# A change to a kernel

A Trainium2 kernel in raw Bass. Each change is traced through the code before it is run; then its result is given, and at the end why.

## The inputs

The reference program's inputs, by name, type and shape:

~~~text
x: float32 [16, 512, 128]
adj: float32 [512, 512]
L0_gnn_Wg0: float32 [128, 128]
L0_gnn_bg0: float32 [128]
L0_gnn_Wg1: float32 [128, 128]
L0_gnn_bg1: float32 [128]
L0_gnn_Wih: float32 [4, 512, 128]
L0_gnn_Whh: float32 [4, 512, 128]
L0_gnn_bih: float32 [4, 512]
L0_gnn_bhh: float32 [4, 512]
L1_gnn_alpha_train: float32 [512]
L1_gnn_w: float32 [128, 128]
L1_gnn_d: float32 [128]
L1_gnn_fc_in_w: float32 [128, 128]
L1_gnn_fc_in_b: float32 [128]
L2_gnn_W1: float32 [128, 128]
L2_gnn_b1: float32 [128]
L2_gnn_W2: float32 [128, 128]
L2_gnn_b2: float32 [128]
L3_gnn_W_lin: float32 [128, 128]
L3_gnn_W_val: float32 [128, 128]
L3_gnn_a: float32 [4, 32]
L3_gnn_W_out: float32 [128, 128]
L3_gnn_src: int32 [256]
L3_gnn_dst: int32 [256]
~~~

## The kernel

This version passes the check below. Parts that the changes do not touch are left out, as marked.

~~~python
from contextlib import ExitStack
import concourse.bass as bass
from concourse import mybir
F32 = mybir.dt.float32
I32 = mybir.dt.int32
ALU = mybir.AluOpType
ACT = mybir.ActivationFunctionType
AX = mybir.AxisListType
ds = bass.ds
P = 128
N = 512
C = N // P
B = 16
D = 128
TINY = 1e-30
HOUSE = N - 2
class Link:
    def __init__(self, eng, sem, lag=0):
        self.eng, self.sem, self.lag, self.n = eng, sem, lag, 0
    def __call__(self, ins):
        self.n += 1
        ins.then_inc(self.sem, 1)
        if self.n > self.lag:
            self.eng.wait_ge(self.sem, self.n - self.lag)
    def start(self, ins):
        self.n += 1
        ins.then_inc(self.sem, 1)
    def wait(self, back=0):
        self.eng.wait_ge(self.sem, self.n - back)
    def flush(self):
        self.eng.wait_ge(self.sem, self.n)
    def now(self, ins):
        self.n += 1
        ins.then_inc(self.sem, 1)
        self.flush()
    def restart(self):
        self.eng.sem_clear(self.sem)
        self.n = 0
def magnitude(dve, out, x):
    return dve.scalar_tensor_tensor(out=out, in0=x, scalar=-1.0, in1=x, op0=ALU.mult, op1=ALU.max)
def take(eng, sem, n=1):
    eng.wait_ge(sem, n)
    eng.sem_inc(sem, -n)
def allocators(nc, ctx):
    def sb(name, shape, dt=F32):
        return ctx.enter_context(nc.sbuf_tensor(name, shape, dt))
    def ps(name, shape, dt=F32):
        return ctx.enter_context(nc.psum_tensor(name, shape, dt))
    def sem(name):
        return ctx.enter_context(nc.semaphore(name))
    return sb, ps, sem
def laplacian(nc, k, adj, x):
    with ExitStack() as ctx:
# ... lines 54 to 70 left out
        def _(sp):
            sp.dma_start(k.adj[:], adj.rearrange("(c p) m -> p c m", p=P)).then_inc(adj_loaded, 16)
            for c in range(C):
                sp.dma_start(k.x[:, c], x[:, c * P:(c + 1) * P, :].rearrange("b p d -> p b d")).then_inc(k.x_loaded, 16)
        @block.gpsimd
        def _(pool):
            link = Link(pool, pool_link)
            link(pool.memset(k.ones[:], 1.0))
            pool.affine_select(out=k.ident[:], in_=k.ones[:], compare_op=ALU.is_equal, fill=0.0, base=0,
                               pattern=[[-1, P]], channel_multiplier=1).then_inc(consts, 1)
            pool.iota(k.iota[:], pattern=[[1, N]], base=0, channel_multiplier=0,
                      allow_small_or_imprecise_dtypes=True).then_inc(consts, 1)
            pool.iota(k.node[:], pattern=[[P, C]], base=0, channel_multiplier=1,
                      allow_small_or_imprecise_dtypes=True).then_inc(consts, 1)
# ... lines 85 to 100 left out
        def _(act):
            act.wait_ge(deg_ready, 1)
            act.activation(sums[:, 5, :], sums[:, 4, :], ACT.Sqrt).then_inc(root_ready, 1)
        @block.vector
        def _(dve):
# ... lines 106 to 124 left out
            dve.wait_ge(root_ready, 1)
            link(dve.reciprocal(inv, root))
            link(dve.tensor_tensor(inv, inv, deg, ALU.mult))
            link(dve.tensor_tensor(root, root, inv, ALU.add))
            link(dve.tensor_scalar(root, root, 0.5, None, ALU.mult))
            link(dve.reciprocal(inv, root))
            link(dve.tensor_tensor(inv, inv, good, ALU.mult))
            for c in range(C):
# ... lines 133 to 144 left out
NB = 32
def tridiagonal(nc, k):
    with ExitStack() as ctx:
        sb, ps, sem = allocators(nc, ctx)
        BF16 = mybir.dt.bfloat16
        PARTS = 3
        A = sb("A", [P, C, N])
# ... lines 152 to 209 left out
        HALF = NB // 2
        def wv(c, h=NB):
            return vwv[:, c, 0:h, 1:3]
        def window(c, start):
            return vwv[:, c].rearrange("p j t -> p (j t)")[:, start:start + 4 * NB]
        def pairs(ap, h=NB):
            return ap[:, 0:2 * h].rearrange("p (j t) -> p j t", t=2)
        def steps_of(steps):
            return ((0, HALF, HALF), (HALF, steps - HALF, NB))
        def panels(eng, panel):
            for c0 in range(C):
                whole = P // NB - (c0 == C - 1)
                with eng.Fori(0, whole) as i:
                    panel(c0, i * NB + c0 * P, NB)
            panel(C - 1, N - NB, HOUSE - (N - NB))
        def flat(ap):
            return ap.rearrange("p c o -> p (c o)")
        @block.gpsimd
        def _(pool):
            link = Link(pool, pool_link)
            link(pool.memset(below[:], 1.0))
            link(pool.affine_select(out=first[:], in_=below[:], compare_op=ALU.is_equal, fill=0.0, base=-1,
                                    pattern=[[P, C], [-1, N]], channel_multiplier=1))
            pool.affine_select(out=below[:], in_=below[:], compare_op=ALU.is_gt, fill=0.0, base=0,
                               pattern=[[P, C], [-1, N]], channel_multiplier=1).then_inc(set_up, 1)
            for t, value in ((k.refl, 0.0), (k.tau, 0.0), (k.off, 0.0), (tiny, TINY)):
                pool.memset(t[:], value).then_inc(set_up, 1)
        @block.tensor
        def _(pe):
            def panel(c0, base, steps):
# ... lines 240 to 242 left out
                def norm_sums():
                    take(pe, xx_ready)
                    pe.matmul(totals[:, 0:2], k.ones[:], xx_sum[:], start=True, stop=True).then_inc(sums_ready, 1)
                for _, count, h in steps_of(steps):
                    with pe.Fori(0, count) as _:
                        take(pe, x_ready)
                        if c0 >= C // 2:
# ... lines 250 to 285 left out
        def _(act):
# ... lines 287 to 289 left out
            def panel(c0, base, steps):
                v = xezv[:, 3, c0:C]
                with act.Fori(0, steps) as j:
                    row = base + j
                    take(act, sums_ready)
                    act.activation(root[:], square, ACT.Sqrt, bias=tiny[:]).then_inc(root_ready, 1)
                    take(act, tau_ready)
                    act.copy(vwv[:, c0:C, ds(j, 1), 0:3:2].rearrange("p c o t -> p c (o t)"),
                             v.unsqueeze(2).broadcast_to([P, C - c0, 2])).then_inc(v_spread, 1)
                    link(act.activation(k.off[:, ds(row, 1)], nb, ACT.Copy, scale=-1.0))
                    link(act.copy(k.tau[:, ds(row, 1)], tau))
                    link(act.copy(k.refl[:, c0:C, ds(row, 1)], v.unsqueeze(2)))
                    act.nop().then_inc(v_kept, 1)
                    link.restart()
                take(act, turned_ready)
                act.copy(wv_t[:, c0 * P:N], change[:, 1, c0 * P:N]).then_inc(sides_ready, 1)
            panels(act, panel)
        @block.vector
        def _(dve):
# ... lines 309 to 311 left out
            link(dve.memset(xezv[:], 0.0))
            link.restart()
            def panel(c0, base, steps):
                n = C - c0
# ... lines 316 to 318 left out
                a_parts = [parts[:, i, c0:C, o:N] for i in range(PARTS)]
                def scaled(out, h, row):
                    return dve.tensor_tensor(out[:, c0:C, 0:2 * h].rearrange("p c (j t) -> p c j t", t=2),
                                             vwv[:, c0:C, 0:h, 0:2],
                                             pairs(row, h).unsqueeze(1).broadcast_to([P, n, h, 2]), ALU.mult)
                link.start(dve.memset(vwv[:], 0.0))
                link.start(dve.tensor_copy(e, flat(first[:, c0:C, ds(base, 1)])))
                link.start(dve.tensor_tensor(x, flat(A[:, c0:C, ds(base, 1)]), flat(below[:, c0:C, ds(base, 1)]), ALU.mult))
                link(dve.tensor_copy(a_parts[0], a))
                dve.nop().then_inc(grown, 1)
# ... lines 329 to 332 left out
                dve.nop().then_inc(panel_clear, 1)
                link.restart()
                def step(j, h):
                    row = base + j
                    link.start(dve.tensor_tensor(xx[:, :, c0:C], xezv[:, 0:2, c0:C],
                                                 xezv[:, 0:1, c0:C].broadcast_to([P, 2, n]), ALU.mult))
# ... lines 339 to 348 left out
                    link.start(dve.tensor_scalar(sgn, alpha, 0.0, 0.5, ALU.is_ge, ALU.subtract))
                    link(dve.reciprocal(q, root[:]))
                    link.start(dve.tensor_scalar(q, q, square, root[:], ALU.mult, ALU.add))
                    take(dve, coef_ready)
# ... lines 353 to 365 left out
                    link.wait(1)
                    link.start(dve.reciprocal(tau, half))
                    link.wait(1)
                    link.start(dve.tensor_reduce(corr[:, c0:C], prod[:, c0:C, 0:2 * h], AX.X, ALU.add))
# ... lines 370 to 374 left out
                    link.wait(3)
                    link.start(dve.tensor_tensor(ae[:, c0:C], flat(A[:, c0:C, ds(row + 1, 1)]), corr[:, c0:C], ALU.subtract))
                    link.wait(2)
                    link.start(dve.scalar_tensor_tensor(out=z, in0=v, scalar=tv1, in1=e, op0=ALU.mult, op1=ALU.subtract))
# ... lines 379 to 387 left out
                    link.start(dve.scalar_tensor_tensor(out=tp[:, c0:C], in0=p[:, c0:C], scalar=tau,
                                                        in1=flat(below[:, c0:C, ds(row, 1)]), op0=ALU.mult, op1=ALU.mult))
                    link(dve.tensor_copy(e, flat(first[:, c0:C, ds(row + 1, 1)])))
                    link.start(dve.scalar_tensor_tensor(out=base_x[:, c0:C], in0=tp[:, c0:C], scalar=v1, in1=ae[:, c0:C],
                                                        op0=ALU.mult, op1=ALU.subtract))
                    link(dve.scalar_tensor_tensor(out=tau_v[:, c0:C], in0=v, scalar=tau,
                                                  in1=flat(below[:, c0:C, ds(row + 1, 1)]), op0=ALU.mult, op1=ALU.mult))
                    link.start(dve.tensor_tensor(base_x[:, c0:C], base_x[:, c0:C], flat(below[:, c0:C, ds(row + 1, 1)]),
                                                 ALU.mult))
                    take(dve, v_spread)
# ... lines 398 to 402 left out
                    link.wait(1)
                    dve.scalar_tensor_tensor(out=vwv[:, c0:C, ds(j, 1), 1:2].rearrange("p c o t -> p (c o t)"), in0=v,
                                             scalar=hk, in1=tp[:, c0:C], op0=ALU.mult, op1=ALU.add).then_inc(grown, 1)
                    link.wait()
                    dve.nop().then_inc(x_ready, 1)
                for start, count, h in steps_of(steps):
                    unroll = 8 if count % 8 == 0 else 2
                    with dve.Fori(0, count // unroll) as j:
                        for u in range(unroll):
                            step(j * unroll + (start + u), h)
                        link.restart()
                take(dve, x_ready)
                take(dve, turned_ready)
                dve.tensor_copy(vw_t[:, o:N], change[:, 0, o:N]).then_inc(sides_ready, 1)
                for r in range(c0, C):
                    take(dve, change_ready)
                    link(dve.tensor_tensor(A[:, r, o:N], A[:, r, o:N], change[:, r, o:N], ALU.subtract))
                link.restart()
            panels(dve, panel)
            for c in range(C):
# ... lines 423 to 428 left out
ROUNDS = 4
CUTS = 15
BLOCK = 8
SPLITS = (N // 32, N // 16, N // 8, N // 4, N // 2)
def eigenvalues(nc, k):
    L = C * CUTS
    H = N // 2
    BF16 = mybir.dt.bfloat16
    EXPONENT, TOP = 0x7F800000, 0x7F000000
    with ExitStack() as ctx:
# ... lines 439 to 480 left out
        def _(pool):
            pool.nop().then_inc(poly_free, 2)
            with pool.Fori(0, (1 + ROUNDS) * H // BLOCK // 2) as _:
                for b in range(2):
                    take(pool, poly_full)
                    take(pool, prod_free)
                    pool.tensor_tensor(prod[:, b], poly[:, b, :, 1:BLOCK + 1, :], poly[:, b, :, 2:BLOCK + 2, :],
                                       ALU.mult).then_inc(prod_full, 1)
                    pool.drain().then_inc(poly_free, 1)
        @block.scalar
        def _(act):
            act.nop().then_inc(prod_free, 2)
            with act.Fori(0, (1 + ROUNDS) * H // BLOCK // 2) as _:
                for b in range(2):
                    take(act, prod_full)
                    take(act, sign_free)
                    act.activation(sign[:, b], prod[:, b], ACT.Sign).then_inc(sign_full, 1)
                    act.drain().then_inc(prod_free, 1)
        @block.tensor
        def _(pe):
            pe.nop().then_inc(sign_free, 2)
            pe.wait_ge(set_up, 2)
            def sweep():
                take(pe, total_clear)
                pe.matmul(total[:], identb[:], zero[:], start=True, stop=True, skip_group_check=True)
                with pe.Fori(0, H // BLOCK // 2) as _:
                    for b in range(2):
                        take(pe, sign_full)
                        for way in range(2):
                            last = pe.matmul(total[:], identb[:], sign[:, b, way].rearrange("p s l -> p (s l)"),
                                             start=False, stop=True, skip_group_check=True)
                        last.then_inc(sign_free, 1)
                pe.drain().then_inc(total_ready, 1)
# ... lines 514 to 519 left out
            last.then_inc(all_passed_ready, 1)
            with pe.Fori(0, ROUNDS) as _:
                sweep()
        @block.vector
        def _(dve):
# ... lines 525 to 529 left out
            link(dve.memset(off2[:], 0.0))
            for way, src in ((0, k.off[:, 0:H - 1]), (1, k.off[:, H:N - 1][:, ::-1])):
                link(dve.scalar_tensor_tensor(out=off2[:, way, 1:H], in0=src, scalar=-1.0, in1=src,
                                              op0=ALU.mult, op1=ALU.mult))
            link(magnitude(dve, span[:], k.diag[:]))
# ... lines 535 to 550 left out
            take(dve, poly_free)
            link.restart()
            pair = Link(dve, dve_link, lag=1)
            def sweep():
                link(dve.memset(poly[:, 0, :, 0, :], 0.0))
                link(dve.memset(poly[:, 0, :, 1, :], 1.0))
                link.restart()
                with dve.Fori(0, H // BLOCK // 4) as i:
                    for turn in range(4):
                        b = turn % 2
                        for s in range(BLOCK):
                            row = i * (4 * BLOCK) + (turn * BLOCK + s)
                            last = s == BLOCK - 1
                            for way in range(2):
                                pair(dve.scalar_tensor_tensor(out=term[:, way, :], in0=flat, scalar=rows[:, way, ds(row, 1)],
                                                              in1=poly[:, b, way, s + 1, :], op0=ALU.subtract, op1=ALU.mult))
                            if last:
                                pair(dve.tensor_scalar(size2[:], poly[:, b, :, s:s + 2, :].bitcast(I32), EXPONENT, None,
                                                       ALU.bitwise_and))
                            for way in range(2):
                                pair(dve.scalar_tensor_tensor(out=poly[:, b, way, s + 2, :], in0=poly[:, b, way, s, :],
                                                              scalar=off2[:, way, ds(row, 1)], in1=term[:, way, :],
                                                              op0=ALU.mult, op1=ALU.subtract))
                                if last and way == 0:
                                    pair(dve.tensor_tensor(size[:], size2[:, :, 0, :], size2[:, :, 1, :], ALU.max))
                                elif last:
                                    pair(dve.tensor_scalar(size[:], size[:], -1.0, float(TOP), ALU.mult, ALU.add))
                        pair.flush()
                        dve.nop().then_inc(poly_full, 1)
                        newest = poly[:, b, :, BLOCK:BLOCK + 2, :]
                        take(dve, poly_free)
                        pair.now(dve.tensor_tensor(poly[:, 1 - b, :, 0:2, :], newest,
                                                   size[:].bitcast(F32).unsqueeze(2).broadcast_to([P, 2, 2, L]), ALU.mult))
                    pair.restart()
                p0, p1, r0, r1 = (poly[:, 0, way, s, :] for way in range(2) for s in range(2))
                e = k.off[:, H - 1:H]
                m = [meet[:, j, :] for j in range(4)]
# ... lines 588 to 601 left out
            sweep()
            link.restart()
            for l in range(L):
                pair(dve.scalar_tensor_tensor(out=passed[:, l % 2, :], in0=need_row[:], scalar=count[:, l:l + 1],
                                              in1=passed[:, l % 2, :], op0=ALU.is_le, op1=ALU.add))
            pair.flush()
            dve.nop().then_inc(passed_ready, 1)
            take(dve, all_passed_ready)
            pair.now(dve.scalar_tensor_tensor(out=k.lam[:], in0=all_passed[:], scalar=width[:], in1=k.lam[:],
                                              op0=ALU.mult, op1=ALU.add))
            pair.restart()
            with dve.Fori(0, ROUNDS) as _:
                link(dve.tensor_scalar(width[:], width[:], 1.0 / (CUTS + 1), None, ALU.mult))
                link(dve.tensor_scalar(steps[:], k.iota[:, 1:CUTS + 1], width[:], None, ALU.mult))
                link(dve.tensor_tensor(cut[:], steps[:].unsqueeze(1).broadcast_to([P, C, CUTS]),
                                       k.lam[:].unsqueeze(2).broadcast_to([P, C, CUTS]), ALU.add))
                link.restart()
                sweep()
                link(dve.tensor_tensor(fewer[:], count[:].rearrange("p (g j) -> p g j", g=C),
                                       need[:].unsqueeze(2).broadcast_to([P, C, CUTS]), ALU.is_ge))
                link(dve.tensor_reduce(moved[:], fewer[:], AX.X, ALU.add))
                link(dve.scalar_tensor_tensor(out=k.lam[:], in0=moved[:], scalar=width[:], in1=k.lam[:],
                                              op0=ALU.mult, op1=ALU.add))
                link.restart()
            link(dve.tensor_scalar(width[:], width[:], 0.5, None, ALU.mult))
            link(dve.tensor_scalar(k.lam[:], k.lam[:], width[:], None, ALU.add))
STEPS = 8
def diffusion_terms(nc, k):
    dt = 1.0 / STEPS
    from math import comb
    with ExitStack() as ctx:
# ... lines 633 to 636 left out
        W = sb("W", [P, D])
# ... lines 638 to 640 left out
        S, q, M = k.S, k.M, k.M
# ... lines 642 to 657 left out
                link(dve.tensor_tensor(S[:, c, here], S[:, c, here], keep[:, here], ALU.add))
            link(dve.tensor_scalar(dcol[:], k.cols[:, 34:35], 0.0, 1.0, ALU.max, ALU.min))
            link(dve.tensor_scalar(scaled[:], k.sq_t[:, 0, :], dcol[:], dt, ALU.mult, ALU.mult))
            link(dve.tensor_copy(power[:, 0, :], k.ident[:]))
            ready.append(link.n)
            dve.wait_ge(pe_done, 1)
            link(dve.tensor_copy(W[:], bank[:, 0, 0:D]))
            link(dve.tensor_copy(power[:, 1, :], W[:]))
            ready.append(link.n)
            for j in range(2, STEPS + 1):
                dve.wait_ge(pe_done, j)
                link(dve.tensor_copy(power[:, j, :], bank[:, j % 2, 0:D]))
                ready.append(link.n)
            for i in range(STEPS + 1):
                link(dve.tensor_scalar(pi[:, i, :], power[:, STEPS - i, :], float(comb(STEPS, i)), None, ALU.mult))
            link(dve.memset(q[:], 0.0))
            for n in range(STEPS):
                for i in range(STEPS - n):
                    link(dve.scalar_tensor_tensor(out=q[:, i, :], in0=power[:, n, :], scalar=dt * comb(n + i, i),
                                                  in1=q[:, i, :], op0=ALU.mult, op1=ALU.add))
            ready.append(link.n)
            dve.wait_ge(pe_done, STEPS + 1)
            for i in range(STEPS + 1):
                link(dve.tensor_tensor(M[:, i, :], bank[:, 2 + i // 4, (i % 4) * D:(i % 4 + 1) * D], q[:, i, :], ALU.add))
                link(dve.tensor_copy(k.r[:, i, :], bank[0:1, 5 + i // 4, (i % 4) * D:(i % 4 + 1) * D]))
            link(dve.tensor_tensor(M[:, 0, :], M[:, 0, :], k.ident[:], ALU.add))
        @block.scalar
        def _(act):
            act.activation(half[:], k.alpha[:], ACT.Sigmoid).then_inc(sig, 1)
        @block.tensor
        def _(pe):
            pe.wait_ge(dve_link, ready[1])
            pe.matmul(bank[:, 0, 0:D], k.sq_t[:, 0, :], scaled[:], start=True, stop=True).then_inc(pe_done, 1)
            for j in range(2, STEPS + 1):
                pe.wait_ge(dve_link, ready[j])
                pe.matmul(bank[:, j % 2, 0:D], W[:], power[:, j - 1, :], start=True, stop=True).then_inc(pe_done, 1)
            pe.wait_ge(dve_link, ready[STEPS + 2])
            for i in range(STEPS + 1):
                pe.matmul(bank[:, 2 + i // 4, (i % 4) * D:(i % 4 + 1) * D], k.w[:, 4, :], pi[:, i, :], start=True, stop=True)
                last = pe.matmul(bank[0:1, 5 + i // 4, (i % 4) * D:(i % 4 + 1) * D], k.cols[:, 33:34], pi[:, i, :],
                                 start=True, stop=True)
            last.then_inc(pe_done, 1)
def vectors_and_diffusion(nc, k):
    with ExitStack() as ctx:
        sb, ps, sem = allocators(nc, ctx)
        acc = sb("horner", [P, 2, C, 8, D])
        bias = sb("horner_bias", [P, 2, C, D])
        bank = ps("horner_ps", [P, 8, N])
        full = sem("horner_full")
        free = sem("horner_free")
        bias_used = sem("horner_bias_used")
        piv = sb("piv", [P, N, 2, C])
        sq = sb("sq", [P, N, 2])
        rec = sb("rec", [P, 2, C])
        gam, mask = k.adj, k.u
        low = sb("low", [P, C])
        norm = sb("norm", [P, C])
        root = sb("vroot", [P, C])
        s = sb("s", [P, 24, C])
        one = sb("one", [P, 16])
        root_ready = sem("vroot_ready")
        norm_ready = sem("norm_ready")
        top_ready = sem("top_ready")
        tops_ready = sem("tops_ready")
        dve_link = sem("vec_dve_link")
        block = ctx.enter_context(nc.Block())
        @block.gpsimd
        def _(pool):
            pool.wait_ge(top_ready, 1)
            pool.partition_all_reduce(one[:, 1:2], one[:, 0:1], P, bass.bass_isa.ReduceOp.max).then_inc(tops_ready, 1)
        @block.tensor
        def _(pe):
            def rows_of(half, j):
                return half * 2 + j // C, j % C
            for i in range(STEPS, -1, -1):
                if i < STEPS:
                    take(pe, bias_used, C)
                for nt in range(C):
                    here = bank[:, nt, 0:D]
                    last = pe.matmul(here, k.ones[0:1, :], k.r[:, i, :], start=True, stop=(i == STEPS))
                    if i < STEPS:
                        for c in range(C):
                            last = pe.matmul(here, k.S[:, c, nt * P:(nt + 1) * P], bias[:, (i + 1) % 2, c, :],
                                             start=False, stop=(c == C - 1))
                    last.then_inc(full, 1)
            take(pe, bias_used, C)
            def step(half, i, src, last_step=False):
                for j in range(8):
                    g, nt = rows_of(half, j)
                    if nt == 0:
                        take(pe, free, C)
                    here = bank[:, j, :]
                    if src is not None:
                        for c in range(C):
                            pe.matmul(here, k.S[:, c, nt * P:(nt + 1) * P],
                                      acc[:, src, c, j // C * 4:j // C * 4 + 4, :].rearrange("p b d -> p (b d)"),
                                      start=(c == 0), stop=False)
                    if last_step:
                        pe.matmul(here.rearrange("p (b d) -> p b d", d=D), k.ident[:],
                                  bias[:, 0, nt:nt + 1, :].broadcast_to([P, 4, D]), start=False, stop=False)
                    for b in range(4):
                        last = pe.matmul(here[:, b * D:(b + 1) * D], k.h[:, g * 4 + b, nt * P:(nt + 1) * P],
                                         k.M[:, ds(i, 1), :].rearrange("p i d -> p (i d)"),
                                         start=(src is None), stop=(src is None or b == 3))
                    last.then_inc(full, 1)
            for half in range(2):
                step(half, STEPS, None)
                step(half, STEPS - 1, 0)
                with pe.Fori(0, (STEPS - 2) // 2) as n:
                    step(half, n * -2 + (STEPS - 2), 1)
                    step(half, n * -2 + (STEPS - 3), 0)
                step(half, 0, 1, last_step=True)
        @block.scalar
        def _(act):
            def evacuate(half, to):
                for j in range(8):
                    g, nt = half * 2 + j // C, j % C
                    take(act, full)
                    there = k.x[:, nt, g * 4:g * 4 + 4, :] if to is None else acc[:, to, nt, j // C * 4:j // C * 4 + 4, :]
                    act.copy(there, bank[:, j, :].rearrange("p (b d) -> p b d", d=D)).then_inc(free, 1)
            act.nop().then_inc(free, 2 * C)
            for i in range(STEPS, -1, -1):
                for nt in range(C):
                    take(act, full)
                    act.copy(bias[:, i % 2, nt, :], bank[:, nt, 0:D]).then_inc(bias_used, 1)
            for half in range(2):
                evacuate(half, 0)
                evacuate(half, 1)
                with act.Fori(0, (STEPS - 2) // 2 - half) as _:
                    evacuate(half, 0)
                    evacuate(half, 1)
                if half:
                    evacuate(half, 0)
                    act.wait_ge(norm_ready, 1)
                    act.activation(root[:], norm[:], ACT.Sqrt).then_inc(root_ready, 1)
                    evacuate(half, 1)
                evacuate(half, None)
        @block.vector
        def _(dve):
            link = Link(dve, dve_link)
            link(dve.tensor_tensor(k.work[:, 0:N], k.off[:], k.off[:], ALU.mult))
            link(dve.tensor_scalar(k.work[:, 0:N], k.work[:, 0:N], 1e-36, -1.0, ALU.max, ALU.mult))
            link(dve.memset(sq[:], 0.0))
            link(dve.tensor_copy(sq[:, 1:N, 0], k.work[:, 0:N - 1]))
            link(dve.tensor_copy(sq[:, 1:N, 1], k.work[:, 0:N - 1][:, ::-1]))
            lam_all = k.lam[:].unsqueeze(1).broadcast_to([P, N, C])
            link(dve.tensor_tensor(piv[:, :, 0, :], k.diag[:].unsqueeze(2).broadcast_to([P, N, C]), lam_all, ALU.subtract))
            link(dve.tensor_tensor(piv[:, :, 1, :], k.diag[:, ::-1].unsqueeze(2).broadcast_to([P, N, C]), lam_all,
                                   ALU.subtract))
            link.restart()
            per = 7
            pair = Link(dve, dve_link, lag=1)
            with dve.Fori(0, (N - 1) // per) as i:
                for j in range(per):
                    def pivots(way, shift):
                        return piv[:, ds(i * per + (j + shift), 1), way, :].rearrange("p o g -> p (o g)")
                    for way in range(2):
                        pair(dve.reciprocal(rec[:, way, :], pivots(way, 0)))
                    for way in range(2):
                        pair(dve.scalar_tensor_tensor(out=pivots(way, 1), in0=rec[:, way, :],
                                                      scalar=sq[:, ds(i * per + (j + 1), 1), way], in1=pivots(way, 1),
                                                      op0=ALU.mult, op1=ALU.add))
                pair.flush()
                pair.restart()
            top = piv[:, :, 0, :].rearrange("p k g -> p g k")
            bottom = piv[:, ::-1, 1, :].rearrange("p k g -> p g k")
            diag = k.diag[:].unsqueeze(1).broadcast_to([P, C, N])
            offs = k.off[:].unsqueeze(1).broadcast_to([P, C, N])
            link(dve.tensor_tensor(gam[:], top, bottom, ALU.add))
            link(dve.tensor_tensor(gam[:], gam[:], diag, ALU.subtract))
            for g in range(C):
                link(dve.tensor_scalar(gam[:, g, :], gam[:, g, :], k.lam[:, g:g + 1], None, ALU.add))
            link(magnitude(dve, gam[:], gam[:]))
            link(dve.tensor_reduce(low[:], gam[:], AX.X, ALU.min))
            for g in range(C):
                link(dve.tensor_scalar(mask[:, g, :], gam[:, g, :], low[:, g:g + 1], None, ALU.is_le))
            both = piv[:].rearrange("p k t g -> p (k t g)")
            link(dve.tensor_scalar(gam[:].rearrange("p g k -> p (g k)"), both[:, 0:C * N], 0.0, TINY, ALU.is_equal, ALU.mult))
            link(dve.tensor_tensor(both[:, 0:C * N], both[:, 0:C * N], gam[:].rearrange("p g k -> p (g k)"), ALU.add))
            link(dve.tensor_scalar(gam[:].rearrange("p g k -> p (g k)"), both[:, C * N:], 0.0, TINY, ALU.is_equal, ALU.mult))
            link(dve.tensor_tensor(both[:, C * N:], both[:, C * N:], gam[:].rearrange("p g k -> p (g k)"), ALU.add))
            link(dve.reciprocal(both, both))
            up, down = top, bottom
            link(dve.scalar_tensor_tensor(out=up, in0=top, scalar=-1.0, in1=offs, op0=ALU.mult, op1=ALU.mult))
            link(dve.memset(down[:, :, 0:1], 0.0))
            link(dve.scalar_tensor_tensor(out=down[:, :, 1:N], in0=bottom[:, :, 1:N], scalar=-1.0,
                                          in1=k.off[:, 0:N - 1].unsqueeze(1).broadcast_to([P, C, N - 1]),
                                          op0=ALU.mult, op1=ALU.mult))
            for g in range(C):
                link(dve.tensor_tensor_scan(gam[:, g, ::-1], up[:, g, ::-1], mask[:, g, ::-1], 0.0, ALU.mult, ALU.add))
                link(dve.tensor_tensor_scan(k.vec[:, g, :], down[:, g, :], mask[:, g, :], 0.0, ALU.mult, ALU.add))
            link(dve.tensor_tensor(k.vec[:], k.vec[:], gam[:], ALU.add))
            link(dve.tensor_tensor(k.vec[:], k.vec[:], mask[:], ALU.subtract))
            link(dve.tensor_tensor(gam[:], k.vec[:], k.vec[:], ALU.mult))
            dve.tensor_reduce(norm[:], gam[:], AX.X, ALU.add).then_inc(norm_ready, 1)
            dve.tensor_copy(one[:, 0:1], k.lam[:, C - 1:C]).then_inc(top_ready, 1)
            dve.wait_ge(root_ready, 1)
            link(dve.reciprocal(norm[:], root[:]))
            dve.wait_ge(tops_ready, 1)
            tol, se, ae = one[:, 2:3], one[:, 3:4], one[:, 4:5]
            link(dve.tensor_scalar(tol, one[:, 1:2], 1.0, 8.0 * 2.0 ** -24, ALU.add, ALU.mult))
            a, b, c, d, big, want, sign, c128, c384, t1, t2 = (s[:, j, :] for j in range(11))
            def join(m, c):
                link(dve.tensor_scalar(se, k.off[:, m - 1:m], 0.0, 2.0, ALU.is_ge, ALU.mult))
                link(dve.tensor_scalar(se, se, -1.0, None, ALU.add))
                link(dve.tensor_tensor(ae, se, k.off[:, m - 1:m], ALU.mult))
                link(dve.tensor_tensor(a, k.vec[:, :, m - 1], norm[:], ALU.mult))
                link(dve.tensor_tensor(b, k.vec[:, :, m], norm[:], ALU.mult))
                link(dve.tensor_scalar(b, b, se, None, ALU.mult))
                link(dve.tensor_tensor(c, a, b, ALU.add))
                link(dve.tensor_tensor(d, a, b, ALU.subtract))
            def signs(out, x, factor=1.0):
                link(dve.tensor_scalar(out, x, 0.0, 2.0 * factor, ALU.is_ge, ALU.mult))
                link(dve.tensor_scalar(out, out, -factor, None, ALU.add))
            signs(sign, k.vec[:, :, 0])
            join(N // 4, c128)
            join(3 * N // 4, c384)
            signs(c128, c128)
            signs(c384, c384)
            for m in SPLITS:
                join(m, c)
                link(magnitude(dve, d, d))
                link(dve.tensor_scalar(d, d, ae, 2.0 ** 0.5, ALU.mult, ALU.mult))
                link(dve.tensor_scalar(d, d, tol, None, ALU.is_gt))
                link(magnitude(dve, a, a))
                link(dve.tensor_scalar(a, a, 1e-3, None, ALU.is_gt))
                link(dve.tensor_tensor(big, a, d, ALU.max))
                signs(want, c, -1.0)
                if m == N // 2:
                    link(magnitude(dve, t1, c))
                    link(dve.tensor_scalar(t1, t1, ae, 2.0 / N ** 0.5, ALU.mult, ALU.mult))
                    link(dve.tensor_scalar(t1, t1, tol, None, ALU.is_le))
                    link(dve.tensor_scalar(t2, k.lam[:], k.diag[:, m:m + 1], None, ALU.subtract))
                    link(magnitude(dve, t2, t2))
                    link(dve.tensor_scalar(one[:, 5:6], ae, 2.0, None, ALU.mult))
                    link(dve.tensor_scalar(t2, t2, one[:, 5:6], None, ALU.is_lt))
                    link(dve.tensor_tensor(t1, t1, t2, ALU.mult))
                    link(dve.tensor_tensor(t2, c128, c384, ALU.mult))
                    link(dve.tensor_scalar(t2, t2, -1.0, None, ALU.add))
                    link(dve.tensor_tensor(t2, t2, t1, ALU.mult))
                    link(dve.tensor_scalar(t2, t2, 1.0, None, ALU.add))
                    link(dve.tensor_tensor(want, want, t2, ALU.mult))
                link(dve.tensor_tensor(want, want, sign, ALU.subtract))
                link(dve.tensor_tensor(want, want, big, ALU.mult))
                link(dve.tensor_tensor(sign, sign, want, ALU.add))
            link(dve.tensor_tensor(sign, sign, norm[:], ALU.mult))
            for g in range(C):
                link(dve.tensor_scalar(k.vec[:, g, :], k.vec[:, g, :], sign[:, g:g + 1], None, ALU.mult))
def back_transform(nc, k):
    LEVELS = 7
    with ExitStack() as ctx:
        sb, ps, sem = allocators(nc, ctx)
        tau_col = sb("tau_col", [P, C])
        junk = sb("bjunk", [P, C, P])
        upper = sb("upper", [P, P])
        pw = sb("pw", [P, 2, C, P])
        inv = sb("inv", [P, C, P])
        refl_t = sb("refl_t", [P, C, N])
        scaled = sb("scaled", [P, N])
        solved = sb("solved", [P, N])
        area = ps("area", [P, 4, N])
        pe_done = sem("bt_pe_done")
        dve_done = sem("bt_dve_done")
        consts = sem("bt_consts")
        dve_link = sem("bt_dve_link")
        block = ctx.enter_context(nc.Block())
        @block.gpsimd
        def _(pool):
            pool.affine_select(out=upper[:], in_=k.ones[:], compare_op=ALU.is_gt, fill=0.0, base=0,
                               pattern=[[1, P]], channel_multiplier=-1).then_inc(consts, 1)
        @block.tensor
        def _(pe):
            turn = [0]
            def mine(last):
                turn[0] += 1
                last.then_inc(pe_done, 1)
                pe.wait_ge(dve_done, turn[0])
            for c in range(C):
                for g in range(C):
                    last = pe.transpose(area[:, c, g * P:(g + 1) * P], k.vec[:, g, c * P:(c + 1) * P], k.ident[:])
            mine(last)
            for b in range(C):
                for c in range(b, C):
                    vb = k.refl[:, c, b * P:(b + 1) * P]
                    last = pe.matmul(area[:, b, 0:P], vb, vb, start=(c == b), stop=(c == C - 1))
            mine(last)
            for b in range(C):
                last = pe.transpose(area[:, b, 0:P], pw[:, 1, b, :], k.ident[:])
            mine(last)
            for j in range(LEVELS):
                if j:
                    for b in range(C):
                        pe.matmul(area[:, 0, b * P:(b + 1) * P], pw[:, 1, b, :], pw[:, 0, b, :], start=True, stop=True)
                        last = pe.matmul(area[:, 1, b * P:(b + 1) * P], pw[:, 0, b, :], pw[:, 1, b, :], start=True, stop=True)
                    mine(last)
                    for b in range(C):
                        last = pe.matmul(area[:, 2, b * P:(b + 1) * P], pw[:, 1, b, :], inv[:, b, :], start=True, stop=True)
                    mine(last)
            for b in range(C):
                for c in range(C):
                    last = pe.transpose(area[:, b, c * P:(c + 1) * P], k.refl[:, c, b * P:(b + 1) * P], k.ident[:])
            mine(last)
            for b in reversed(range(C)):
                for c in range(b, C):
                    last = pe.matmul(area[:, 0, :], k.refl[:, c, b * P:(b + 1) * P], k.u[:, c, :],
                                     start=(c == b), stop=(c == C - 1))
                mine(last)
                mine(pe.matmul(area[:, 0, :], inv[:, b, :], scaled[:], start=True, stop=True))
                for c in range(b, C):
                    last = pe.matmul(area[:, c, :], refl_t[:, b, c * P:(c + 1) * P], solved[:], start=True, stop=True)
                mine(last)
            for i in range(C):
                for c in range(C):
                    last = pe.transpose(area[:, i, c * P:(c + 1) * P], k.u[:, c, i * P:(i + 1) * P], k.ident[:])
# ... lines 972 to 975 left out
            def theirs():
                turn[0] += 1
                dve.wait_ge(pe_done, turn[0])
            def done():
                dve.drain().then_inc(dve_done, 1)
# ... lines 981 to 1039 left out
        def _(sp):
            sp.wait_ge(k.x_loaded, 16 * C)
        @block.scalar
        def _(act):
            def get(to, name, view):
                act.dma_start(to, view(ins[name])).then_inc(loaded, 16)
            get(wih[:], "L0_gnn_Wih", lambda w: w.rearrange("s (g r) d -> r (s g) d", r=P))
            get(whh[:], "L0_gnn_Whh", lambda w: w.rearrange("s (g r) d -> r (s g) d", r=P))
            for i, name in enumerate(("L1_gnn_w", "L3_gnn_W_lin", "L3_gnn_W_val", "L3_gnn_W_out")):
                get(square[:, i, :], name, lambda w: w)
            for i, name in enumerate(("L0_gnn_Wg0", "L0_gnn_Wg1", "L2_gnn_W1", "L2_gnn_W2", "L1_gnn_fc_in_w")):
                get(k.w[:, i, :], name, lambda w: w)
            act.wait_ge(loaded, 16 * 11)
# ... lines 1053 to 1084 left out
        def _(dve):
            for j, to in enumerate((k.wih_t, k.whh_t)):
                dve.wait_ge(turned, j + 1)
                dve.tensor_copy(to[:], area[:].rearrange("p s (g r) -> p (s g) r", r=P)).then_inc(used, 1)
            dve.wait_ge(turned, 3)
            dve.tensor_copy(k.sq_t[:], area[:, 0, :].rearrange("p (i m) -> p i m", m=P)).then_inc(used, 1)
            dve.tensor_copy(k.cols[:], area[:, 1, 0:36]).then_inc(used, 1)
            dve.wait_ge(used, 4)
            dve.tensor_tensor(k.gate_bias[:], k.cols[:, 0:16], k.cols[:, 16:32], ALU.add).then_inc(used, 1)
            dve.wait_ge(used, 5)
# ... lines 1095 to 1167 left out
        def _(act):
            for i in range(B + 3):
                b = i - 1
                if 0 <= b < B:
                    act.wait_ge(ready[1], b + 1)
                    if b >= 2:
                        act.wait_ge(ready[2], b - 1)
                    act.activation(hidden[:, b % 2, :], bank[1][:, b % 2, :], ACT.Relu).then_inc(done[1], 1)
                b = i - 3
                if 0 <= b < B:
                    act.wait_ge(ready[3], b + 2)
                    act.activation(k.h[:, b, :], bank[3][:, b % 2, :], ACT.Relu).then_inc(done[3], 1)
def lstms(nc, k):
    with ExitStack() as ctx:
# ... lines 1182 to 1197 left out
        FUNCS = (ACT.Sigmoid, ACT.Sigmoid, ACT.Tanh, ACT.Sigmoid)
        def windows(s, nb, nw, i, slot, t):
            return k.h[:, ds(i * (2 * nb) + slot * nb, nb), t:t + s * (nw - 1) + 1:s]
        @block.tensor
        def _(pe):
            for s, nb, nw in plan:
                w = (s - 1) * 4
                n = nb * nw
                with pe.Fori(0, B // nb // 2) as i:
                    for t in range(s):
                        for slot in range(2):
# ... lines 1209 to 1226 left out
        def _(act):
            for slot in range(2):
                act.nop().then_inc(gates_read[slot], 1)
            for s, nb, nw in plan:
                w = (s - 1) * 4
                n = nb * nw
                with act.Fori(0, B // nb // 2) as _:
                    for t in range(s):
                        for slot in range(2):
# ... lines 1236 to 1248 left out
        def _(dve):
# ... lines 1250 to 1252 left out
            for s, nb, nw in plan:
                n = nb * nw
                with dve.Fori(0, B // nb // 2) as i:
                    for t in range(s):
                        for slot in range(2):
# ... lines 1258 to 1266 left out
                        for slot in range(2):
# ... lines 1268 to 1271 left out
                            else:
                                split = "p (b w) -> p b w"
                                dve.tensor_tensor(windows(s, nb, nw, i, slot, t), og.rearrange(split, w=nw),
                                                  th.rearrange(split, w=nw), ALU.mult).then_inc(state_ready[slot], 1)
                    link.restart()
def add_turned(nc, k):
    with ExitStack() as ctx:
# ... lines 1279 to 1284 left out
        def _(pe):
            for b in range(B):
                if b >= 4:
                    pe.wait_ge(used, b - 3)
                for c in range(C):
                    last = pe.transpose(bank[:, b % 4, c * P:(c + 1) * P], k.h[:, b, c * P:(c + 1) * P], k.ident[:])
                last.then_inc(ready, 1)
        @block.vector
        def _(dve):
            for b in range(B):
                dve.wait_ge(ready, b + 1)
                xb = k.x[:, :, b, :]
                dve.tensor_tensor(xb, xb, bank[:, b % 4, :].rearrange("p (c d) -> p c d", d=D), ALU.add)\
                    .then_inc(used, 1)
def layer_norm(nc, k, tag, out=None):
    R = C * B
    with ExitStack() as ctx:
# ... lines 1302 to 1304 left out
        root = sb("root" + tag, [P, R])
        sq = sb("sq" + tag, [P, C, B, D])
        centred = sem("centred" + tag)
        squared = sem("squared" + tag)
# ... lines 1309 to 1314 left out
        def _(act):
            for c in range(C):
                act.wait_ge(centred, c + 1)
                act.activation(sq[:, c], k.x[:, c], ACT.Square).then_inc(squared, 1)
            act.wait_ge(var_ready, 1)
            act.activation(root[:], var[:], ACT.Sqrt).then_inc(root_ready, 1)
        @block.vector
        def _(dve):
            link = Link(dve, dve_link)
            per = lambda t, c: t[:, c * B:(c + 1) * B]
            for c in range(C):
                link(dve.tensor_reduce(per(mean, c), k.x[:, c], AX.X, ALU.add))
                link(dve.tensor_scalar(per(mean, c), per(mean, c), 1.0 / D, None, ALU.mult))
                dve.tensor_tensor(k.x[:, c], k.x[:, c], per(mean, c).unsqueeze(2).broadcast_to([P, B, D]),
                                  ALU.subtract).then_inc(centred, 1)
            for c in range(C):
                dve.wait_ge(squared, c + 1)
                link(dve.tensor_reduce(per(var, c), sq[:, c], AX.X, ALU.add))
            dve.tensor_scalar(var[:], var[:], 1.0 / D, 1e-5, ALU.mult, ALU.add).then_inc(var_ready, 1)
            dve.wait_ge(root_ready, 1)
            link(dve.reciprocal(root[:], root[:]))
            for c in range(C):
                link(dve.tensor_tensor(k.x[:, c], k.x[:, c], per(root, c).unsqueeze(2).broadcast_to([P, B, D]),
                                       ALU.mult))
        @block.sync
        def _(sp):
            if out is not None:
                for c in range(C):
                    sp.wait_ge(dve_link, 3 * C + 2 + c)
                    sp.dma_start(out[:, c * P:(c + 1) * P, :].rearrange("b p d -> p b d"), k.x[:, c]).then_inc(stored, 16)
                sp.wait_ge(stored, 16 * C)
# ... lines 1346 to 1354 left out
        def _(pe):
            for b in range(B):
                if b >= 4:
                    pe.wait_ge((used_dve, used_act)[b % 2], (b - 4) // 2 + 1)
                for c in range(C):
                    last = pe.transpose(bank[:, b % 4, c * P:(c + 1) * P], k.x[:, c, b, :], k.ident[:])
                last.then_inc(ready, 1)
        @block.vector
        def _(dve):
            for b in range(0, B, 2):
                dve.wait_ge(ready, b + 1)
                dve.tensor_copy(k.h[:, b, :], bank[:, b % 4, :]).then_inc(used_dve, 1)
        @block.scalar
        def _(act):
            for b in range(1, B, 2):
                act.wait_ge(ready, b + 1)
                act.copy(k.h[:, b, :], bank[:, b % 4, :]).then_inc(used_act, 1)
# ... lines 1372 to 1444 left out
        def _(act):
            for b in range(B):
                act.wait_ge(ready[1], b + 1)
                if b >= 2:
                    act.wait_ge(ready[2], b - 1)
                act.activation(hid[:, b % 2, :], bank[1][:, b % 2, :], ACT.Relu, bias=k.cols[:, 32:33])\
                    .then_inc(done[1], 1)
E = 256
HEADS = 4
EC = E // P
def attention(nc, k):
    DH = D // HEADS
    with ExitStack() as ctx:
# ... lines 1458 to 1470 left out
        a_wide = sb("a_wide", [P, HEADS, P])
        pair = sb("pair", [P, 2, 2, E])
        gath = sb("gath", [P, B, E])
        lrelu = sb("lrelu", [P, B, E])
# ... lines 1475 to 1491 left out
        def _(pool):
            pool.memset(a_cols[:], 0.0).then_inc(pool_done, 1)
# ... lines 1494 to 1496 left out
            def theirs():
                turn[0] += 1
                pe.wait_ge(dve_done, turn[0])
            def mine(last):
                last.then_inc(pe_done, 1)
# ... lines 1502 to 1584 left out
        def _(act):
            act.wait_ge(to_act, 1)
            act.activation(log_row[:], tmp[:, 0, :], ACT.Ln).then_inc(act_done, 1)
            act.wait_ge(to_act, 2)
            act.activation(score[:], top[:], ACT.Exp).then_inc(act_done, 1)
        @block.vector
        def _(dve):
            link = Link(dve, dve_link)
            turn = [0]
            def theirs():
                turn[0] += 1
                dve.wait_ge(pe_done, turn[0])
            def mine():
                dve.drain().then_inc(dve_done, 1)
# ... lines 1599 to 1636 left out
            for b in range(0, B, 2):
                theirs()
                flat = lrelu[:, b:b + 2, :].rearrange("p b e -> p (b e)")
                two = pair[:, 0, :, :].rearrange("p b e -> p (b e)")
                link(dve.tensor_copy(two, area[:, b // 2 % 2, :]))
                link(dve.scalar_tensor_tensor(out=flat, in0=two, scalar=0.2, in1=two, op0=ALU.mult, op1=ALU.max))
# ... lines 1643 to 1649 left out
            for b in range(0, B, 2):
                for h in range(HEADS):
                    theirs()
                    for half_ in range(2):
                        for f in range(EC):
                            link(dve.tensor_tensor(pair[:, half_, f, :], area[:, 6 + n % 2, half_ * E:(half_ + 1) * E],
                                                   mask[:, f, :], ALU.add))
                    for half_ in range(2):
                        link(dve.tensor_reduce(top[:, :, b + half_, h], pair[:, half_, :, :], AX.X, ALU.max))
                    mine()
                    n += 1
# ... lines 1661 to 1667 left out
            theirs()
            link(dve.reciprocal(den[:].rearrange("p e j -> p (e j)"), area[:, 0, 0:2 * 64]))
            link(dve.tensor_tensor(score[:].rearrange("p e b h -> p (e b h)"), score[:].rearrange("p e b h -> p (e b h)"),
                                   den[:].rearrange("p e j -> p (e j)"), ALU.mult))
# ... lines 1672 to 1714 left out
            k.adj = sb("adj_sb", [P, C, N])
# ... lines 1716 to 1738 left out
                k.S = sb("S", [P, C, N])
# ... lines 1740 to 1749 left out
def kernel(**inputs):
# ... lines 1751 to 1756 left out
    for name in inputs:
        a = _np.ascontiguousarray(inputs[name])
        arrays[name + "_dram"] = a
        ins[name] = nc.dram_tensor(name + "_dram", a.shape, _mybir.dt.from_np(a.dtype), kind="ExternalInput").ap()
    out = nc.dram_tensor("out_dram", (16, 512, 128), _mybir.dt.float32, kind="ExternalOutput").ap()
    build(nc, ins, out)
    r = _run(nc, [arrays], core_ids=[0])
    return r.results[0]["out_dram"]
~~~

## The check

Each version is built for the chip and then run in the instruction-level simulator with its race detector on. The run must end, and the outputs must be finite and agree with the reference within bounds. A version can fail by a data race, a semaphore race, a deadlock, NaN or inf, wrong values, a read of memory that it has not written, or a refusal by the build. The simulator fills memory that was never written with NaN and refuses most reads of bytes that still belong to an earlier tile. The race detector takes semaphore waits and drains, with what follows from them, as order. Queue order serves between TensorE's matmuls and transposes, except in the row-tile case below; on another engine it does not order a compute instruction's write after an earlier compute instruction's read, whatever the distance. It also counts as data races, when nothing orders them, two engines on one PSUM bank and 32-partition quadrant, reads included; two matmuls from different row tiles of one tiling mode into one bank and quadrant; and two Pool instructions in which different Q7 cores both read or both write the same 16 partitions, the cores being counted from each operand's start partition. A wait on an engine's compute instruction covers its earlier compute instructions. Most reads of SBUF or PSUM bytes last written under another tensor's name are refused, padding included.

## Change 1, to the kernel above

~~~diff
--- before.py
+++ after.py
@@ -805,20 +805,15 @@
             link(dve.tensor_tensor(piv[:, :, 1, :], k.diag[:, ::-1].unsqueeze(2).broadcast_to([P, N, C]), lam_all,
                                    ALU.subtract))
             link.restart()
-            per = 7
             pair = Link(dve, dve_link, lag=1)
-            with dve.Fori(0, (N - 1) // per) as i:
-                for j in range(per):
-                    def pivots(way, shift):
-                        return piv[:, ds(i * per + (j + shift), 1), way, :].rearrange("p o g -> p (o g)")
-                    for way in range(2):
-                        pair(dve.reciprocal(rec[:, way, :], pivots(way, 0)))
-                    for way in range(2):
-                        pair(dve.scalar_tensor_tensor(out=pivots(way, 1), in0=rec[:, way, :],
-                                                      scalar=sq[:, ds(i * per + (j + 1), 1), way], in1=pivots(way, 1),
-                                                      op0=ALU.mult, op1=ALU.add))
-                pair.flush()
-                pair.restart()
+            for row in range(N - 1):
+                for way in range(2):
+                    pair(dve.reciprocal(rec[:, way, :], piv[:, row, way, :]))
+                for way in range(2):
+                    pair(dve.scalar_tensor_tensor(out=piv[:, row + 1, way, :], in0=rec[:, way, :],
+                                                  scalar=sq[:, row + 1, way:way + 1], in1=piv[:, row + 1, way, :],
+                                                  op0=ALU.mult, op1=ALU.add))
+            pair.flush()
             top = piv[:, :, 0, :].rearrange("p k g -> p g k")
             bottom = piv[:, ::-1, 1, :].rearrange("p k g -> p g k")
             diag = k.diag[:].unsqueeze(1).broadcast_to([P, C, N])
~~~

### Trace

1. The diff is one hunk, in the vector block of `vectors_and_diffusion`.
   - `per = 7` and the `dve.Fori(0, (N - 1) // per)` loop with its `pivots` helper go.
   - A Python loop `for row in range(N - 1)` replaces them. It works on `piv`, `rec` and `sq` with static indices, through `pair` (semaphore `dve_link`, lag 1).
   - `pair.flush()` now stands once after the loop instead of once per trip.
   - `pair.restart()` is gone.

   No tensor, PSUM bank or engine is added.

2. Row coverage. The old loop ran (512 - 1) // 7 = 73 trips of 7, which is 511 rows, with indices 0 to 510 read and 1 to 511 written. The new loop has `row` from 0 to 510 and writes `row + 1` from 1 to 511. First trip: read `piv[:, 0]`, write `piv[:, 1]`, scalar `sq[:, 1]`. Middle trip 255: read 255, write 256. Last trip 510: read 510, write 511, scalar `sq[:, 511]`. `piv` is `[P, N, 2, C]` and `sq` is `[P, N, 2]`, so every index is in bounds and the coverage is the same.

3. Operand shapes. `piv[:, row, way, :]` is `[128, 4]`, as the old rearranged view was. `rec[:, way, :]` is `[128, 4]`. `sq[:, row + 1, way:way + 1]` is `[128, 1]`, which is the per-partition scalar form the old `sq[:, ds(...), way]` gave. All are fp32 in SBUF, written under the same names: `piv` by the two `tensor_tensor` subtractions, `sq` by `memset` plus two copies. Legal and initialised.

4. Is the order inside the unrolled loop kept by lag 1? `Link.__call__` raises `n`, increments the semaphore, and waits for `n - 1` once `n > 1`. `link.restart()` clears the semaphore just before, so counting starts at 0, and `pair` starts with `n = 0`.
   - n=1: reciprocal way 0, no wait after it.
   - n=2: reciprocal way 1, then wait for 1.
   - n=3: update way 0 reads `rec[:, 0]`, finished at 1; then wait for 2.
   - n=4: update way 1 reads `rec[:, 1]`, finished at 2; then wait for 3.
   - n=5: next row, way 0: reads `piv[:, 1, 0]`, finished at 3, and overwrites `rec[:, 0]`, whose reader was n=3. Then wait for 4.
   - n=6: way 1: reads `piv[:, 1, 1]`, finished at 4, overwrites `rec[:, 1]`, last read by n=4.

   The pattern repeats every four instructions. On the middle trip 255 the numbers are 1021 to 1024, and on the last trip they are 2041 to 2044. The recurrence stays ordered throughout.

5. State after the loop. `pair.flush()` executes `self.eng.wait_ge(self.sem, self.n)` with `n = 2044`. All 2044 instructions are finished at that point, so `piv` is complete for later readers. Whether a value of 2044 fits a semaphore is something the Trainium skill does not say; nothing printed rests on a bound there.

6. Who uses `dve_link` next? Both `link = Link(dve, dve_link)` and `pair = Link(dve, dve_link, lag=1)` hold the same semaphore but keep separate counters. The removed `pair.restart()` ran `self.eng.sem_clear(self.sem)` on each trip, the last one included, so `link` (whose own `n` was put back to 0 by `link.restart()`) used to resume with the semaphore at 0. Now the semaphore stands at 2044 while `link.n` is 0. Does any later line bring them back together? From `link(dve.tensor_tensor(gam[:], top, bottom, ALU.add))` to the end of the function there is no `restart`, no `sem_clear` and no rebuild of `link`. All those lines are printed.

7. Run the next calls with numbers.
   - `link(dve.tensor_tensor(gam[:], top, bottom, ALU.add))`: `n = 1`, the instruction will raise 2044 to 2045, then `wait_ge(dve_link, 1)`. The value is already 2044, so the wait passes without the instruction having finished.
   - `link(dve.tensor_tensor(gam[:], gam[:], diag, ALU.subtract))`: `n = 2`, reads `gam` that the previous instruction may still be writing. Its own `wait_ge(dve_link, 2)` passes at once too.
   - The `tensor_scalar` calls on `gam[:, g, :]` have `n` from 3 to 6, every threshold far under 2044.

   The tail has perhaps a few hundred `link` calls, so `link.n` never reaches 2044 and none of these waits orders anything.

8. Does queue order on VectorE cover that? The Trainium skill's VectorE page says the drain between instructions is not a data-visibility fence, and that a same-engine read after write with no semaphore was measured stale. The check likewise counts only waits and drains as order here. No drain or other semaphore lies between the two `gam` instructions: the first wait on another semaphore is `dve.wait_ge(root_ready, 1)`, well after `norm`. So the write of `gam` and its read by the subtraction are unordered.

9. Other consequences. The same hole follows for `low`, `mask`, `both`, the scans into `gam` and `k.vec`, and the `norm`, `sign` and `s` temporaries. `norm_ready` increments on the reduce itself, so ScalarE's handshake still works, though the reduce's own input is unordered. No wait lost its increments, since all thresholds are met early, so a hang does not arise. All increments of `dve_link` come from one engine and no clear remains beside them, so the waits are stale rather than met by competing increments.

10. Weighing. The unrolled recurrence is sound. The lost clear leaves the semaphore 2044 ahead of `link`, and the first pair after the loop, writing then reading `gam`, is an unordered read after write on every schedule. Wrong values could follow but would come behind it. The forecast is a data race reported at the `gam` instructions directly after `pair.flush()`.

Verdict before the run: it fails with a data race (chance of passing: 3 in 100).

### Result

The version failed with a data race.

~~~text
RaceCondition: Single-core race (core 0)
READ(adj_sb) without proper synchronization with prior op WRITE(adj_sb) which is DVE instruction #26981, but this READ is only synchronized with DVE instructions through #26980.
Prior Instruction I-18410 : DVE TensorTensor wait:S[vec_dve_link]>=2044 out=[dt.float32@adj_sb_set:[[2048, 128], [1, 2048]]] in=[dt.float32@piv_set:[[4096, 128], [1, 4], [8, 512]], dt.float32@piv_set+4092:[[4096, 128], [1, 4], [-8, 512]]] op=AluOpType.add  update:S[vec_dve_link]++1
Current Instruction I-18412 : DVE TensorTensor wait:S[vec_dve_link]>=1 out=[dt.float32@adj_sb_set:[[2048, 128], [1, 2048]]] in=[dt.float32@adj_sb_set:[[2048, 128], [1, 2048]], dt.float32@diag_set:[[512, 128], [0, 4], [1, 512]]] op=AluOpType.subtract  update:S[vec_dve_link]++1
~~~

## Trying a fix

Steps 6 to 8 of the trace found this. In the message, instruction I-18410 waits for `vec_dve_link` at 2044, which is `pair.flush()`, and writes `adj_sb`, that is `gam`. I-18412 reads it behind a wait for only 1. The repair must clear the semaphore once, after that flush.

~~~diff
--- before.py
+++ after.py
@@ -815,4 +815,5 @@
                                                   op0=ALU.mult, op1=ALU.add))
             pair.flush()
+            pair.restart()
             top = piv[:, :, 0, :].rearrange("p k g -> p g k")
             bottom = piv[:, ::-1, 1, :].rearrange("p k g -> p g k")
~~~

The clear follows a wait for all 2044 increments, so none is in flight, and `link.n` is 0 when the semaphore is 0. Each later `link` call then waits for its own instruction, as in the passing kernel. The unrolled recurrence itself keeps its lag-1 order. What remains is a limit on code size or on the count 2044; the failing run already built and got past that wait, which weighs against both. Chance of passing: 94 in 100.

The patched version passed the check.

The run confirms the repair: the built version passes with the recurrence still unrolled, though it was not run on a chip. One clear after the flush cures the fault. It adds no wait, because `restart()` only clears the semaphore and zeroes `pair.n`. `link.n` was already 0, and `pair` is not called again in this function. Of what the change removed, only the clear comes back, once after the loop instead of once per trip. The printed lines show no second place to mend.

## Why change 1 failed

The rule is that a wait on a count orders an instruction only if the semaphore cannot reach that count without it. The code of `Link` gives it: `wait_ge` compares the shared semaphore with a private `n`. Before the change, the last trip's `pair.restart()` kept the two equal.

Queue order does not replace the wait. The Trainium skill's VectorE page says that the drain does not make a same-engine read after write safe, and stale data was measured on trn2. A chip would therefore be exposed too (not run).

The trace in hindsight. The forecast of the trace was right, down to the `gam` instructions. Step 6 decided it, and steps 7 and 8 carried it to those instructions; all three hold. The numbers recount: 73 × 7 = 511 rows, 511 × 4 = 2044 increments, 1021 to 1024 at row 255, 2041 to 2044 at row 510. The patched version passed with the flush's wait for 2044 in it, which settles step 5's doubt about that value for the build and the simulator. Step 7's "perhaps a few hundred" was an estimate; the printed tail stays far below 2044 calls.

To carry over. When a loop with a semaphore clear at its end is unrolled, check every other counter object on that semaphore: without the clear, a counter that restarts at 0 has its waits met early.
